# A change to a kernel

A Trainium2 kernel in raw Bass. Each change is traced through the code before it is run; then its result is given, and at the end why.

## The inputs

From the reference program:

~~~python
kernel_name = 'mk_macaron_d1_jaxref_r8_663ae5'
_drawn_inputs = setup_inputs
def setup_inputs(seed: int=0):
    np.random.seed(seed)
    _w = jnp.asarray
    def _L0_attn_setup():
        import jax, jax.numpy as jnp
        import numpy as np
        import math
        DIM_EMB = 128
        DIM_QK = 128
        DIM_V = 128
        NORM_FACT = 1.0 / math.sqrt(DIM_EMB)
        key = jax.random.key(seed)
        k0, k1, k2, k3 = jax.random.split(key, 4)
        x = jax.random.normal(k0, (4, 512, DIM_EMB), dtype=jnp.float32)
        s = 1.0 / math.sqrt(DIM_EMB)
        Wq = jax.random.uniform(k1, (DIM_QK, DIM_EMB), jnp.float32, -s, s)
        Wk = jax.random.uniform(k2, (DIM_QK, DIM_EMB), jnp.float32, -s, s)
        Wv = jax.random.uniform(k3, (DIM_V, DIM_EMB), jnp.float32, -s, s)
        return {'x': x, 'Wq': Wq, 'Wk': Wk, 'Wv': Wv}
    _L0_attn_in = _L0_attn_setup()
    def _L0_ffn_setup():
        import jax, jax.numpy as jnp
        import numpy as np
        TOP_K = 8
        key = jax.random.key(seed)
        ks = jax.random.split(key, 6)
        B, S, D, F, E = (2, 128, 128, 64, 64)
        x = jax.random.normal(ks[0], (B, S, D), dtype=jnp.float32)
        centroids = jax.random.normal(ks[1], (E, D), dtype=jnp.float32) * 0.05
        expert_biases = jnp.zeros((E,), dtype=jnp.float32)
        Ws_up = jax.random.normal(ks[2], (D, F), dtype=jnp.float32) / np.sqrt(D)
        Ws_down = jax.random.normal(ks[3], (F, D), dtype=jnp.float32) / np.sqrt(F)
        W_up = jax.random.normal(ks[4], (E, D, F), dtype=jnp.float32) / np.sqrt(D)
        W_down = jax.random.normal(ks[5], (E, F, D), dtype=jnp.float32) / np.sqrt(F)
        return {'x': x, 'centroids': centroids, 'expert_biases': expert_biases, 'Ws_up': Ws_up, 'Ws_down': Ws_down, 'W_up': W_up, 'W_down': W_down}
    _L0_ffn_in = _L0_ffn_setup()
    _d = {'L0_attn_x': _L0_attn_in['x'], 'L0_attn_Wq': _L0_attn_in['Wq'], 'L0_attn_Wk': _L0_attn_in['Wk'], 'L0_attn_Wv': _L0_attn_in['Wv'], 'L0_ffn_centroids': _L0_ffn_in['centroids'], 'L0_ffn_expert_biases': _L0_ffn_in['expert_biases'], 'L0_ffn_Ws_up': _L0_ffn_in['Ws_up'], 'L0_ffn_Ws_down': _L0_ffn_in['Ws_down'], 'L0_ffn_W_up': _L0_ffn_in['W_up'], 'L0_ffn_W_down': _L0_ffn_in['W_down']}
    _x0 = _d['L0_attn_x']
    _d['L0_attn_x'] = jax.random.normal(jax.random.fold_in(jax.random.key(seed), 1), (1, 2048, 128), dtype=_x0.dtype)
    del _x0
    return _d
def setup_inputs(seed=0):
    import zlib
    import numpy as np
    out = dict(_drawn_inputs(seed))
    spreads = {'L0_ffn_expert_biases': (0.0, 0.1)}
    factors = {}
    for name, (base, spread) in spreads.items():
        noise = np.random.default_rng([zlib.crc32(name.encode()), seed]).standard_normal(out[name].shape)
        drawn = base * np.exp(spread * noise) if base else spread * noise
        out[name] = jnp.asarray(drawn.astype(out[name].dtype))
    for name, factor in factors.items():
        out[name] = (out[name] * factor).astype(out[name].dtype)
    return out
~~~

## The kernel

This version passes the check below. Parts that the changes do not touch are left out, as marked.

~~~python
import itertools
from contextlib import ExitStack
import concourse.bass as bass
from concourse import mybir
F32 = mybir.dt.float32
F32R = mybir.dt.float32r
ALU = mybir.AluOpType
ACT = mybir.ActivationFunctionType
AX = mybir.AxisListType.X
P = 128
CH = 512
TPC = CH // P
EPS = 1e-5
TOP = 8
LAG = 5
NG, NGP = 4, 6
NH = 4
NB = 6
EARLY = 6
STORE = 30
GT = 2
# ... lines 22 to 27 stand in the diff
LAST_SHARE = (0, 0, 1, 3)
LOWEST = -3.4e38
TINY = 1e-15
def macaron_kernel(nc, x_d, wup_d, wdn_d, wsup_d, wsdn_d, cent_d, bias_d, wq_d, wk_d, wv_d, gates_d, out_d):
    T, D = x_d.shape
    E = cent_d.shape[1]
    F = wsup_d.shape[1]
    assert D == P and 2 * F == P and 2 * E == P and T % CH == 0
    NT = T // P
    NCH = T // CH
    PAIRS = E // 2
    UNITS = PAIRS + 1
    NQ = NT // GT
    GW = GT * P
    KB = T // CH
    NORM = 1.0 / float(D) ** 0.5
# ... lines 44 to 48 left out
    with ExitStack() as ctx:
        def sb(name, shape, dt=F32, stack=ctx):
            return stack.enter_context(nc.sbuf_tensor(name, shape, dt))
        def sem(name):
            return ctx.enter_context(nc.semaphore(name))
        x = sb("x", [P, NT, D])
        ident = sb("ident", [P, P])
        spread = sb("spread", [P, E], F32R)
        wup = [sb("wup_hi", [P, E * F], F32R), sb("wup_lo", [P, E * F], F32R)]
        wdn = [sb("wdn_hi", [P, PAIRS, D], F32R), sb("wdn_lo", [P, PAIRS, D], F32R)]
# ... lines 59 to 68 left out
        qT = [sb("qT_hi", [P, T], F32R), sb("qT_lo", [P, T], F32R)]
        kT = [sb("kT_hi", [P, T], F32R), sb("kT_lo", [P, T], F32R)]
# ... lines 71 to 75 left out
        bias = sb("bias", [P, E])
        mhalf = sb("mhalf", [P, TPC])
        eps = sb("eps", [P, 6])
# ... lines 79 to 83 left out
        stat = sb("stat", [P, 2, TPC, 6])
        mv = sb("mv", [P, 2, TPC, 2])
        rs = sb("rs", [P, 2, 4, TPC])
# ... lines 87 to 100 left out
        yT = sb("yT", [P, CH], F32, ffn)
        xn2 = sb("xn2", [P, TPC, D], F32, ffn)
        gpart = [sb("gpart_hi", [P, NGP, CH], F32R, ffn), sb("gpart_lo", [P, NGP, CH], F32R, ffn)]
# ... lines 104 to 114 left out
        bank = [ctx.enter_context(nc.psum_tensor(f"bank{i}", [P, CH], F32)) for i in range(4)]
        lrow = ctx.enter_context(nc.psum_tensor("lrow", [P, 4 * CH], F32))
        hid = [lrow[:, i * CH:(i + 1) * CH] for i in range(NH)]
        gate = [bank[3][:, :], bank[1][:, :]]
        yacc = [bank[0], bank[1]]
        mp, mq = bank[2], bank[3]
        tb, ob = [bank[2], bank[3]], [bank[0], bank[1]]
        s_x = [sem(f"x_in{c}") for c in range(NCH)]
        s_x0b = sem("x_in0_second_half")
        s_small, s_value, s_qk, s_bias = sem("small_in"), sem("value_in"), sem("qk_in"), sem("bias_in")
        s_eps, s_zero = sem("eps_made"), sem("cw_zeroed")
        j_out, j_aff, j_silu, j_hi, j_lo = (sem("shared_" + n) for n in ("and_aff", "aff_copied", "silu", "hi", "lo"))
        p_rec = sem("p_reciprocal")
        s_pad = sem("wsdn_pad_zeroed")
        f_xT, f_hi, f_lo, f_bias = (sem("first_" + n) for n in ("xT", "hi", "lo", "biased"))
        s_raw = [sem(f"raw_in{i}") for i in range(NR)]
        s_out = sem("out_stored")
        s_pool = sem("pool_step")
        s_id, s_spread = sem("ident_made"), sem("spread_made")
        s_wh, s_wl = sem("small_hi_made"), sem("small_lo_made")
        s_whi = sem("weight_piece_hi")
        s_w = sem("weight_piece_split")
        s_sel = sem("sel_piece_made")
        s_gates, s_gout = sem("gates_copied"), sem("gates_stored")
        s_wide = [sem(f"gates_spread{i}") for i in range(NB)]
        s_hid, s_gate = sem("hidden_ready"), sem("gate_ready")
        s_silu, s_gated = sem("silu_done"), sem("gated_done")
        s_ghi, s_glo, s_glop = sem("gated_hi_done"), sem("gated_lo_done_dve"), sem("gated_lo_done_pool")
        s_down = sem("down_done")
        s_dve = sem("dve_step")
# ... lines 145 to 155 stand in the diff
        wqT = [qT[h][:, 0:D] for h in range(2)]
        wkT = [qT[h][:, D:2 * D] for h in range(2)]
        def chunk(parts, c):
            return [a[:, c * CH:(c + 1) * CH] for a in parts]
        def proj_bank(c):
            return bank[c // 3][:, :] if c else mq[:, :]
        def values(c, h):
            return v[h][:, c * TPC:(c + 1) * TPC, :]
        def gate_bank(u, n):
            return bank[2][:, :] if n == NCH and u in (2, 4) else gate[(u + 1) % 2]
        def early_unit(u, n):
            return n % NCH == 0 and 1 <= u <= EARLY
        def nth_gated(u, n):
            return n * PAIRS + u
        def nth_spread(u, n):
            return n // NCH * EARLY + u - 1
        def landed(u, n):
            slot, last = (nth_gated(u, n) - 1) % NB, nth_gated(u, n) - 1
            return sum(not early_unit(w % PAIRS + 1, w // PAIRS) for w in range(slot, last + 1, NB))
        def slot_of(u, n):
            return (nth_gated(u, n) - 1) % NB
        def place(u, n):
            return n * PAIRS + u + n // NCH
        def unit_at(U):
            f, at = divmod(U, NCH * PAIRS + 1)
# ... lines 181 to 183 left out
        def joint(n):
            return n - n // NCH
# ... lines 186 to 192 left out
        def wait_low(eng, U):
            pool = on_pool(U)
            eng.wait_ge(s_glop if pool else s_glo, lows(U, pool))
# ... lines 196 to 264 left out
        def _(pool):
            steps = [0]
            def link(ins):
                steps[0] += 1
                ins.then_inc(s_pool, 1)
                pool.wait_ge(s_pool, steps[0])
            def rstd(k, n, stats, done):
# ... lines 272 to 327 left out
        def _(act):
            def silu_unit(u, n):
                U = place(u, n)
# ... lines 331 to 337 left out
                if n == NCH and u == EARLY:
                    wait_low(act, place(0, n))
                nc.scalar.activation(dst[0:m, :], hid[U % NH][0:m, :], ACT.Silu).then_inc(s_silu, 1)
            def hi_unit(u, n):
                U = place(u, n)
# ... lines 343 to 347 left out
                if U >= NGP:
                    act.wait_ge(s_down, U - NGP + 1)
                nc.scalar.copy(gpart[0][0:m, U % NGP, :], gated_at(U)[0:m, :]).then_inc(s_ghi, 1)
            def pro_hi(n):
                act.wait_ge(p_xT, n + 1)
                nc.scalar.copy(xnT[n // NCH][0][:, n % 2, :], mp[:, :]).then_inc(p_hi, 1)
            def joint_aff(n):
                act.wait_ge(j_out, joint(n))
                nc.scalar.copy(affT[:, :], mq[0:E, :]).then_inc(j_aff, 1)
            def joint_silu(n):
                nc.scalar.activation(mq[E:P, :], mq[E:P, :], ACT.Silu).then_inc(j_silu, 1)
            def joint_hi(n):
                act.wait_ge(j_silu, joint(n))
                nc.scalar.copy(shared[E:P, :], mq[E:P, :]).then_inc(j_hi, 1)
            def pro_sil(n):
# ... lines 363 to 365 left out
                    act.wait_ge(p_bias, n)
                dst = flat(sil) if n == NCH else mp[:, 0:TPC * E]
                nc.scalar.activation(dst, flat(aff[n // NCH]), ACT.Silu).then_inc(p_sil, 1)
            def pro_cwT(n):
                act.wait_ge(p_cwT, n + 1)
                if n % NCH == 0:
                    nc.scalar.copy(cwT[:, :], mp[:, :]).then_inc(p_cwr, 1)
                if n:
                    act.wait_ge(s_gout, 16 * n)
                nc.scalar.copy(gates[:, :], mp[0:E, :]).then_inc(s_gates, 1)
            def epi_y(n):
                act.wait_ge(s_down, place(PAIRS, n) + 1)
# ... lines 378 to 389 stand in the diff
            def epi_proj_hi(c):
                act.wait_ge(e_pr, c + 1)
                nc.scalar.copy(chunk(qT, c)[0], proj_bank(c)).then_inc(e_prhi, 1)
            def turned_hi():
                act.wait_ge(w_T, 1)
                nc.scalar.copy(qT[0][:, 0:2 * D], bank[1][:, 0:2 * D]).then_inc(w_hi, 1)
            def qk_hi():
                act.wait_ge(w_A, 1)
                nc.scalar.copy(wqk[0], bank[1][:, 2 * D:3 * D]).then_inc(w_Ahi, 1)
            def piece_hi(k):
                act.wait_ge(s_raw[k % NR], 16 * (k // NR + 1))
                nc.scalar.copy(piece(k, 0), raw[:, k % NR, :]).then_inc(s_whi, 1)
            def make_sel():
                cols = spread[:, 0:2 * EARLY].bitcast(F32).rearrange("p (i e) -> p i e", e=2)
                nc.scalar.copy(sel[:, :, :, :], cols.unsqueeze(3).to_broadcast([P, EARLY, 2, F])).then_inc(s_sel, 1)
            def first_hi(h):
                act.wait_ge((f_xT, p_xT)[h], 1)
                nc.scalar.copy(xnT[0][0][:, 0, h * GW:(h + 1) * GW], (mp, mq)[h][:, 0:GW]).then_inc((f_hi, p_hi)[h], 1)
            act.dma_start(x[:, 2:TPC, :], x_v[:, 0, GT:TPC, :]).then_inc(s_x0b, 16)
# ... lines 409 to 414 left out
            nc.scalar.copy(small[0][:, 0:E + F], raws[:, 0:E + F]).then_inc(s_wh, 1)
            act.wait_ge(p_st, 1)
            nc.scalar.activation(rs[:, 0, 0, :], mv[:, 0, :, 1], ACT.Sqrt, bias=eps[:, 0:1]).then_inc(p_rs, 1)
            nc.scalar.activation(eps[:, 2:3], eps[:, 0:1], ACT.Sigmoid)
            for f in range(2):
                for c in range(NCH):
                    n = f * NCH + c
                    if c == 0:
                        if f == 0:
# ... lines 424 to 427 left out
                            nc.scalar.copy(small[0][:, E + F:LOADED], raws[:, E + F:LOADED]).then_inc(s_wh, 1)
                            nc.scalar.copy(wsdn[0][:, :], rawd[:, :]).then_inc(s_wh, 1)
# ... lines 430 to 432 left out
                            nc.scalar.activation(flat(sil), bank[0][:, 0:TPC * E], ACT.Sigmoid).then_inc(p_sil, 1)
# ... lines 434 to 442 left out
                    for u in range(7 if n == NCH else min(c, 1), UNITS):
# ... lines 444 to 461 left out
                                pro_cwT(n + 1)
                        if c:
                            if u == LAG + 1:
                                epi_y(n - 1)
                            if f == 0 and u == 27:
                                epi_hi(c - 1)
                            if n == 1 and u == 31:
                                epi_proj_hi(0)
                        if n == 0 and u == 13:
                            turned_hi()
                        if n == 0 and u == 19:
# ... lines 473 to 488 stand in the diff
                if f == 0:
                    def exp_bank(t, j):
                        if j == 0:
                            act.wait_ge(a_mx, t + 1)
                        if t:
                            act.wait_ge(a_t, KB * (t - 1) + j + 1)
                        nc.scalar.activation(prow[:, j * CH:(j + 1) * CH], lrow[:, j * CH:(j + 1) * CH], ACT.Exp,
                                             bias=nmax[:, t % 2:t % 2 + 1], accum_out=psums[:, t, j:j + 1]).then_inc(a_exp, 1)
                    def turn_hi(t, q):
                        act.wait_ge(a_t, 4 * t + q + 1)
                        if t // GT >= 2 and t % GT == 0 and q == 0:
                            act.wait_ge(a_o, t // GT - 1)
                        nc.scalar.copy(pT[0][:, t // GT % 2, 4 * q:4 * q + 4, t % GT * P:(t % GT + 1) * P],
                                       tb[q % 2][:, :].rearrange("p (k n) -> p k n", n=P)).then_inc(a_thi, 1)
                    def o_copy(g):
# ... lines 504 to 506 left out
                        nc.scalar.copy(oT[0][:, :], ob[g % 2][:, 0:GW]).then_inc(a_oc, 1)
                    for t in range(NT):
# ... lines 509 to 542 left out
        def _(dve):
            steps = [0]
            def link(ins):
                steps[0] += 1
                ins.then_inc(s_dve, 1)
                dve.wait_ge(s_dve, steps[0])
            def gate_unit(u, n):
                U = place(u, n)
# ... lines 551 to 562 left out
                nc.vector.tensor_tensor(gated_at(U), a, b, ALU.mult).then_inc(s_gated, 1)
            def lo_unit(u, n):
                if not on_pool(place(u, n)):
                    low_part(nc.vector, place(u, n)).then_inc(s_glo, 1)
            def raw_stats(k, c, tiles):
                for i in tiles:
                    ins = nc.vector.bn_stats(stat[:, k, i, :], x[:, c * TPC + i, :])
                return ins
            def stats(k, c, done, tiles=range(TPC)):
                link(raw_stats(k, c, tiles))
                for i in range(TPC):
                    ins = nc.vector.bn_aggr(mv[:, k, i, :], stat[:, k, i, :])
                ins.then_inc(done, 1)
            def newton(k, ve, t, r):
                y = rs[:, k, 1, :]
                link(nc.vector.tensor_tensor(t, y, ve, ALU.mult))
                link(nc.vector.scalar_tensor_tensor(out=t, in0=t, scalar=-0.5, in1=y, op0=ALU.mult, op1=ALU.mult))
                link(nc.vector.scalar_tensor_tensor(out=r, in0=t, scalar=1.5, in1=y, op0=ALU.add, op1=ALU.mult))
            def normed(k, n, c, dst, ready, done, tiles):
                free = yacc[n % 2] if k else mp
                ve, t, r = (free[:, TPC * E + i * TPC:TPC * E + (i + 1) * TPC] for i in range(3))
                if 0 in tiles:
                    dve.wait_ge(ready, n + 1)
                    dve.wait_ge(e_y if k else s_gates, n + k)
                    if n == NCH + 1:
                        dve.wait_ge(s_gated, nth_gated(4, NCH))
                    link(nc.vector.tensor_scalar(ve, mv[:, k, :, 1], EPS, None, ALU.add))
                    newton(k, ve, t, r)
                for i in tiles:
                    nc.vector.scalar_tensor_tensor(out=dst[:, i, :], in0=x[:, c * TPC + i, :], scalar=mv[:, k, i, 0:1],
                                                   in1=r[:, i:i + 1].to_broadcast([P, D]), op0=ALU.subtract,
                                                   op1=ALU.mult).then_inc(done, 1)
            def attention_normed():
                dve.wait_ge(p_rs, NCH + 1)
                newton(0, *(rs[:, 0, i, :] for i in (0, 2, 3)))
# ... lines 598 to 609 stand in the diff
                nc.vector.tensor_tensor(lo, mp[:, :], hi.bitcast(F32), ALU.subtract).then_inc(p_lo, 1)
            def joint_lo(n):
                dve.wait_ge(j_hi, joint(n))
                nc.vector.tensor_tensor(shared[0:F, :], mq[F:P, :], shared[F:P, :].bitcast(F32), ALU.subtract).then_inc(j_lo, 1)
            def bc(ap):
                return ap.unsqueeze(1).to_broadcast([P, TPC, E])
            def pro_aff(n, step):
                f = n // NCH
                ps = mp[:, 0:TPC * E].rearrange("p (t e) -> p t e", e=E)
                if step == 0:
                    dve.wait_ge(p_aff, n + 1)
                    link(nc.vector.tensor_scalar(rec[:, :, :], ps, 0.0, 2 * TINY, ALU.is_ge, ALU.mult))
                    nc.vector.scalar_tensor_tensor(out=aff[f][:, :, :], in0=ps, scalar=TINY, in1=rec[:, :, :],
                                                   op0=ALU.subtract, op1=ALU.add).then_inc(p_affs, 1)
                else:
                    nc.vector.tensor_tensor(biased[f][:, :, :], ps, bc(bias[:, :]), ALU.add).then_inc(p_bias, 1)
            def reciprocal(n, half):
                dve.wait_ge(p_affs, n)
                some = slice(half * GT, (half + 1) * GT)
                nc.vector.reciprocal(rec[:, some, :], aff[n // NCH][:, some, :]).then_inc(p_rec, 1)
            def pro_top(n, step):
# ... lines 631 to 634 left out
                if step == 1:
                    dve.wait_ge(p_bias, n)
                    for i in range(TPC):
                        ins = nc.vector.max(top[:, i, :], b[:, i, :])
                    ins.then_inc(p_max, 1)
                if step == 2:
                    dve.wait_ge(p_max, n + 1)
                    for i in range(TPC):
                        ins = nc.vector.match_replace(rest[:, i, :], top[:, i, :], b[:, i, :], LOWEST)
# ... lines 644 to 649 left out
                    nc.vector.scalar_tensor_tensor(out=out, in0=rest[:, :, :], scalar=LOWEST, in1=other,
                                                   op0=ALU.is_equal, op1=ALU.mult).then_inc(p_top, 1)
            def first_normed():
                dve.wait_ge(p_rs, 1)
                link(nc.vector.reciprocal(rs[:, 0, 3, :], rs[:, 0, 0, :]))
                for i in range(TPC):
                    nc.vector.tensor_scalar(xn[0][:, i, :], x[:, i, :], mv[:, 0, i, 0:1],
                                            rs[:, 0, 3, i:i + 1], ALU.subtract, ALU.mult).then_inc(p_xn, 1)
            def first_lo(h):
                dve.wait_ge((f_hi, p_hi)[h], 1)
                hi, lo = (a[:, 0, h * GW:(h + 1) * GW] for a in xnT[0])
                nc.vector.tensor_tensor(lo, (mp, mq)[h][:, 0:GW], hi.bitcast(F32), ALU.subtract).then_inc((f_lo, p_lo)[h], 1)
            def first_top():
# ... lines 663 to 668 left out
                for i in range(TPC):
                    ins = nc.vector.max(top[:, i, :], b[:, i, :])
                ins.then_inc(p_max, 1)
                dve.wait_ge(p_max, 1)
                for i in range(TPC):
                    ins = nc.vector.match_replace(rest[:, i, :], top[:, i, :], b[:, i, :], LOWEST)
# ... lines 675 to 698 left out
            def epi_x(n, c):
                dve.wait_ge(e_yT, n + 1)
                nc.vector.tensor_tensor(x[:, c * TPC:(c + 1) * TPC, :], x[:, c * TPC:(c + 1) * TPC, :],
                                        mq[:, :].rearrange("p (t d) -> p t d", d=D), ALU.add).then_inc(e_x, 1)
            def epi_lo(c):
                dve.wait_ge(e_hi, c + 1)
                hi, lo = chunk(kT, c)
                nc.vector.tensor_tensor(lo, mq[:, :], hi.bitcast(F32), ALU.subtract).then_inc(e_lo, 1)
            def epi_proj_lo(c):
                dve.wait_ge(e_prhi, c + 1)
                hi, lo = chunk(qT, c)
                nc.vector.tensor_tensor(lo, proj_bank(c), hi.bitcast(F32), ALU.subtract).then_inc(e_prlo, 1)
# ... lines 711 to 716 left out
            def epi_stats(c):
                dve.wait_ge(e_x, c + 1)
                stats(1, c, e_st)
# ... lines 720 to 732 left out
            for f in range(2):
                for c in range(NCH):
# ... lines 735 to 757 left out
                    for u in range(5 if n == NCH else min(c, 1), UNITS):
# ... lines 759 to 789 left out
                        if c:
                            if u == 9:
                                epi_x(n - 1, c - 1)
                            if f == 0:
                                if u == 10:
                                    epi_stats(c - 1)
                                if u == 20:
                                    if c > 1:
                                        dve.wait_ge(e_v, c - 1)
                                    normed(1, c - 1, c - 1, xn2, e_rs, e_xn, (0, 1))
                                if u == 21:
                                    normed(1, c - 1, c - 1, xn2, e_rs, e_xn, (2, 3))
                                if u == 27:
                                    epi_lo(c - 1)
                                if u == 32 and c == 1:
                                    epi_proj_lo(0)
                        if n == 0 and u == 14:
                            turned_lo()
                        if n == 0 and u == 20:
                            qk_lo()
# ... lines 810 to 832 stand in the diff
                            dve.wait_ge(e_v, NCH)
                        dve.wait_ge(a_thi, 4 * t + q + 1)
                        at = (slice(None), t // GT % 2, slice(4 * q, 4 * q + 4), slice(t % GT * P, (t % GT + 1) * P))
                        nc.vector.tensor_tensor(pT[1][at], tb[q % 2][:, :].rearrange("p (k n) -> p k n", n=P),
                                                pT[0][at].bitcast(F32), ALU.subtract).then_inc(a_tlo, 1)
                    def inverse(g):
                        link(nc.vector.tensor_reduce(pinv[:, g % 2, :, 0], psums[:, GT * g:GT * (g + 1), :], AX, ALU.add))
                        link(nc.vector.reciprocal(pinv[:, g % 2, :, 1], pinv[:, g % 2, :, 0]))
                        link(nc.vector.tensor_scalar(pinv[:, g % 2, :, 0], pinv[:, g % 2, :, 1], NORM, None, ALU.mult))
                    def lo_o(g):
                        dve.wait_ge(a_oc, g + 1)
                        if g:
                            dve.wait_ge(a_oT, g)
                        nc.vector.tensor_tensor(oT[1][:, :], ob[g % 2][:, 0:GW], oT[0][:, :].bitcast(F32), ALU.subtract).then_inc(a_ol, 1)
                    def add_o(g):
# ... lines 848 to 850 left out
                        for i in range(GT):
                            ins = nc.vector.scalar_tensor_tensor(
                                out=x[:, GT * g + i, :], in0=ob[g % 2][:, GW + i * P:GW + (i + 1) * P],
                                scalar=pinv[:, g % 2, i, 0:1], in1=x[:, GT * g + i, :], op0=ALU.mult, op1=ALU.add)
                        ins.then_inc(a_x, 1)
# ... lines 856 to 904 left out
        def _(pe):
# ... lines 906 to 909 left out
            def up(u, n):
                U = place(u, n)
                if n == 0 and u and (u - 1) % (PAIRS // WP) == 0:
                    pe.wait_ge(s_w, 2 * ((u - 1) // (PAIRS // WP)) + 1)
# ... lines 914 to 919 left out
            def spread_gate(u, n):
                if early_unit(u, n):
                    if u > 2:
                        pe.wait_ge(s_gated, nth_gated(u - 2, n))
                    if u == 1:
                        pe.wait_ge(s_sel, n // NCH + 1)
                        if n:
                            pe.wait_ge(a_tlo, 4 * NT)
# ... lines 928 to 931 left out
                    one = sel[:, u - 1, :, :].rearrange("p e f -> p (e f)")
                    nc.tensor.matmul(gate_bank(u, n), one, cwT[:, :], start=True, stop=True).then_inc(s_gate, 1)
            def down(u, n):
                U = place(u, n)
                m = P if u else F
                if n == 0 and u and (u - 1) % (PAIRS // WP) == 0:
                    pe.wait_ge(s_w, 2 * ((u - 1) // (PAIRS // WP)) + 2)
                if U == 0:
                    pe.wait_ge(s_wl, 3)
                wait_low(pe, U)
                w = [a[:, u - 1, :] for a in wdn] if u else [a[0:F, :] for a in wsdn]
                g = [a[0:m, U % NGP, :] for a in gpart]
# ... lines 944 to 950 stand in the diff
                    pe.wait_ge(e_x, n - 1)
                else:
                    pe.wait_ge(s_gated, (n - 1) * PAIRS + EARLY)
                product(mq[:, :], [s[:, 0:E + F] for s in small], [a[:, n % 2, :] for a in xnT[n // NCH]]).then_inc(j_out, 1)
            def joint_turn(n):
                pe.wait_ge(j_aff, joint(n))
                for i in range(TPC):
                    ins = nc.tensor.transpose(mp[:, i * E:(i + 1) * E], affT[:, i * P:(i + 1) * P], ident[0:E, 0:E])
                ins.then_inc(p_aff, 1)
            def joint_down(n):
                if n == 1:
                    pe.wait_ge(w_Alo, 1)
                    pe.wait_ge(s_wl, 4)
                if n % NCH >= 2:
                    pe.wait_ge(e_y, n - 1)
                pe.wait_ge(j_lo, joint(n))
                y = yacc[n % 2][:, :]
                nc.tensor.matmul(y, wsdn_pad[:, :], shared[:, :], start=True, stop=False)
                nc.tensor.matmul(y, wsdn[0][:, :], shared[:, :], start=False, stop=False)
            def turn(src, ps, done):
                for i in range(TPC):
                    ins = nc.tensor.transpose(ps[:, i * P:(i + 1) * P], src[:, i * P:(i + 1) * P], ident[:, :])
                ins.then_inc(done, 1)
            def turn_tiles(src, ps, ready, n, done):
                for i in range(TPC):
                    pe.wait_ge(ready, TPC * n + i + 1)
                    ins = nc.tensor.transpose(ps[:, i * P:(i + 1) * P], src[:, i, :], ident[:, :])
                ins.then_inc(done, 1)
# ... lines 979 to 984 left out
            def pro_aff(n):
                pe.wait_ge(p_lo, n + 1)
                for i in range(TPC):
                    ins = product(mp[:, i * E:(i + 1) * E], [a[:, n % 2, i * P:(i + 1) * P] for a in xnT[n // NCH]], cen)
                ins.then_inc(p_aff, 1)
            def pro_cw(n):
# ... lines 991 to 993 left out
                else:
                    for i in range(TPC):
                        ins = nc.tensor.transpose(mp[0:E, i * P:(i + 1) * P], cw2[:, i, 0:E], ident[:, :])
                    ins.then_inc(p_cwT, 1)
            def epi_yT(n):
                pe.wait_ge(e_y, n + 1)
                pe.wait_ge(j_lo, joint(n + 1))
                if 0 < n < NCH:
                    pe.wait_ge(e_prlo, 1)
                    pe.wait_ge(e_lo, n)
                elif n == 0:
                    pe.wait_ge(s_gated, EARLY)
                else:
                    pe.wait_ge(e_x, n)
                turn(yT, mq, e_yT)
            def epi_xT(c):
                pe.wait_ge(j_lo, min(c + 2, NCH - 1))
                turn_tiles(xn2, mq, e_xn, c, e_xT)
            def epi_proj(c):
                pe.wait_ge(e_lo, c + 1)
                product(proj_bank(c), wqk, chunk(kT, c)).then_inc(e_pr, 1)
            def turn_weights():
                pe.wait_ge(s_qk, 16 * 2)
                pe.wait_ge(s_gated, EARLY)
                for i in range(2):
                    ins = nc.tensor.transpose(bank[1][:, i * D:(i + 1) * D], raw_qk[:, i * D:(i + 1) * D], ident[:, :])
                ins.then_inc(w_T, 1)
            def qk_weights():
                pe.wait_ge(w_lo, 1)
                product(bank[1][:, 2 * D:3 * D], wqT, wkT).then_inc(w_A, 1)
            def keep_warm(times):
                for _ in range(times):
                    nc.tensor.matmul(bank[1][:, 0:GW], ident[:, :], ident[:, :].unsqueeze(1).to_broadcast([P, GW // P, P]),
                                     start=True, stop=True)
            def logits(t, j):
                if t:
                    pe.wait_ge(a_exp, KB * (t - 1) + j + 1)
                if t % TPC == 0 and j == 0:
# ... lines 1032 to 1045 stand in the diff
                    pe.wait_ge(p_xn, i + 1)
                    ins = nc.tensor.transpose((mp, mq)[h][:, at:at + P], xn[0][:, i, :], ident[:, :])
                    if i % GT == GT - 1:
                        ins.then_inc((f_xT, p_xT)[h], 1)
            def first_aff():
                pe.wait_ge(s_wl, 1)
                for i in range(TPC):
                    pe.wait_ge((f_lo, p_lo)[i // GT], 1)
                    ins = product(bank[0][:, i * E:(i + 1) * E], [a[:, 0, i * P:(i + 1) * P] for a in xnT[0]], cen)
                ins.then_inc(p_aff, 1)
            def stay_awake(times):
                for _ in range(times):
                    nc.tensor.matmul(bank[1][:, 0:GW], ident[:, :], ident[:, :].unsqueeze(1).to_broadcast([P, GW // P, P]),
# ... lines 1059 to 1061 left out
            for f in range(2):
                for c in range(NCH):
# ... lines 1064 to 1075 left out
                    for u in range(LEADS[1] if n == NCH else min(c, 1), UNITS):
# ... lines 1077 to 1087 left out
                        elif c:
                            down(PAIRS - LAG + u, n - 1)
                            if u == LAG:
# ... lines 1091 to 1099 left out
                                pro_cw(n + 1)
                        if c:
                            if u == 8:
                                epi_yT(n - 1)
                            if f == 0:
                                if u == 26:
                                    epi_xT(c - 1)
                                if u == 30 and c == 1:
                                    epi_proj(0)
                        if n == 0 and u == 12:
                            turn_weights()
# ... lines 1111 to 1138 stand in the diff
                        pe.wait_ge(a_exp, KB * t + q + 1)
                        if 4 * t + q >= 2:
                            pe.wait_ge(a_tlo, 4 * t + q - 1)
                        if q == 0 and t == T_XT:
                            pe.wait_ge(p_lo, NCH + 1)
                        if q == 0 and t == T_AFF:
                            pe.wait_ge(p_bias, NCH)
                        turn(prow[:, q * CH:(q + 1) * CH], tb[q % 2], a_t)
                    def weigh(g, ks):
                        for k in ks:
                            if k == 0 and g < 2:
                                pe.wait_ge(e_prlo, NCH - 1 + g)
                                pe.wait_ge(e_v, NCH)
                            if k == 0 and g >= 2:
                                pe.wait_ge(a_x, g - 1)
                            if k % 4 == 0:
                                pe.wait_ge(a_tlo, 4 * (GT * g + GT - 1) + k // 4 + 1)
                            p = [a[:, g % 2, k, :] for a in pT]
                            o = ob[g % 2][:, 0:GW]
                            nc.tensor.matmul(o, v[0][:, k, :], p[1], start=(k == 0), stop=False)
                            nc.tensor.matmul(o, v[1][:, k, :], p[0], start=False, stop=False)
                            ins = nc.tensor.matmul(o, v[0][:, k, :], p[0], start=False, stop=(k == NT - 1))
                            if k == NT - 1:
                                ins.then_inc(a_o, 1)
                    def turn_o(g):
                        pe.wait_ge(a_ol, g + 1)
                        for i in range(GT):
                            ins = product(ob[g % 2][:, GW + i * D:GW + (i + 1) * D],
                                          [a[:, i * P:(i + 1) * P] for a in oT], wv)
                        ins.then_inc(a_oT, 1)
                    half = NT // GT
                    for t in range(NT):
                        g = t // GT
                        at = t % GT * half
                        for j, n_k in enumerate(SHARE if t < NT - 1 else LAST_SHARE):
# ... lines 1174 to 1176 left out
                            if j == KB - 1:
                                if t == 1:
                                    pe.wait_ge(e_prlo, 2)
# ... lines 1180 to 1248 left out
~~~

## The check

Each version is built for the chip and then run in the instruction-level simulator with its race detector on. The run must end, and the outputs must be finite and agree with the reference within bounds. A version can fail by a data race, a semaphore race, a deadlock, NaN or inf, wrong values, a read of memory that it has not written, or a refusal by the build. The simulator fills memory that was never written with NaN and refuses most reads of bytes that still belong to an earlier tile. The race detector takes semaphore waits and drains, with what follows from them, as order. Queue order serves between TensorE's matmuls and transposes, except in the row-tile case below; on another engine it does not order a compute instruction's write after an earlier compute instruction's read, whatever the distance. It also counts as data races, when nothing orders them, two engines on one PSUM bank and 32-partition quadrant, reads included; two matmuls from different row tiles of one tiling mode into one bank and quadrant; and two Pool instructions in which different Q7 cores both read or both write the same 16 partitions, the cores being counted from each operand's start partition. A wait on an engine's compute instruction covers its earlier compute instructions. Most reads of SBUF or PSUM bytes last written under another tensor's name are refused, padding included.

## Change 1, to the kernel above

~~~diff
--- before.py
+++ after.py
@@ -22,6 +22,7 @@
 PRE = 3
 FIRST = 12
 LEADS = (4, 7)
+ENDING = ((28, 0), (29, 0), (30, 0), (28, 1), (31, 0), (32, 0), (29, 1), (30, 1), (31, 1), (32, 1))
 WARM = 5
 T_XT, T_AFF = 12, 13
 SHARE = (0, 0, 1, 7)
@@ -145,11 +146,13 @@
         p_st, p_rs, p_xn, p_xT, p_hi, p_lo = (sem("p_" + n) for n in ("stats", "rstd", "xn", "xT", "hi", "lo"))
         p_aff, p_affs, p_bias, p_max, p_sil, p_top, p_w, p_inv, p_cw, p_cwT, p_cwr = (
             sem("p_" + n) for n in ("aff", "aff_read", "biased", "max", "sil", "top", "w", "inv", "cw", "cwT", "cwT_read"))
-        z_y, z_yT, z_x = (sem("z_" + n) for n in ("y", "yT", "x"))
+        z_x = sem("z_x")
         e_y, e_yT, e_x, e_st, e_rs, e_xn, e_xT, e_hi, e_lo = (
             sem("e_" + n) for n in ("y", "yT", "x", "stats", "rstd", "xn", "xT", "hi", "lo"))
         e_pr, e_prhi, e_prlo = sem("e_proj"), sem("e_proj_hi"), sem("e_proj_lo")
         e_vhi, e_v = sem("e_value_hi"), sem("e_value_lo")
+        h_ya, h_y, h_yb, h_yT, h_x, h_st, h_rs, h_xT, h_hi, h_lo = (
+            sem("half_" + n) for n in ("y_first", "y", "y_whole", "yT", "x", "stats", "rstd", "xT", "hi", "lo"))
         w_T, w_hi, w_lo, w_A, w_Ahi, w_Alo = (sem("w_" + n) for n in ("turned", "turned_hi", "turned_lo", "qk", "qk_hi", "qk_lo"))
         a_l, a_mx, a_exp, a_t, a_thi, a_tlo = (sem("a_" + n) for n in ("logits", "max", "exp", "pT", "pT_hi", "pT_lo"))
         a_o, a_oc, a_ol, a_oT, a_x = (sem("a_" + n) for n in ("o", "o_hi", "o_lo", "oT", "x"))
@@ -378,12 +381,24 @@
                 if n:
                     act.wait_ge(e_yT, n)
                 nc.scalar.mul(yT[:, :], yacc[n % 2][:, :], 0.5).then_inc(e_y, 1)
+            def last_y(n):
+                act.wait_ge(s_down, place(UNITS - LAG - 1, n) + 1)
+                act.wait_ge(e_yT, n)
+                nc.scalar.mul(yT[:, :], yacc[1][:, :], 0.5).then_inc(h_ya, 1)
             def last_rms():
                 nc.scalar.activation(eps[:, 4:5], eps[:, 0:1], ACT.Sqrt)
+                act.wait_ge(h_st, 1)
+                nc.scalar.activation(rs[:, 1, 0, 0:GT], mv[:, 1, 0:GT, 1], ACT.Sqrt, bias=eps[:, 0:1]).then_inc(h_rs, 1)
                 epi_proj_hi(1)
                 act.wait_ge(e_st, NCH)
-                nc.scalar.activation(rs[:, 1, 0, :], mv[:, 1, :, 1], ACT.Sqrt, bias=eps[:, 0:1]).then_inc(e_rs, 1)
+                nc.scalar.activation(rs[:, 1, 0, GT:TPC], mv[:, 1, GT:TPC, 1], ACT.Sqrt, bias=eps[:, 0:1]).then_inc(e_rs, 1)
                 nc.scalar.activation(eps[:, 5:6], eps[:, 0:1], ACT.Exp)
+            def last_hi():
+                k = chunk(kT, NCH - 1)[0]
+                act.wait_ge(h_xT, 1)
+                nc.scalar.copy(k[:, 0:GW], mq[:, 0:GW]).then_inc(h_hi, 1)
+                act.wait_ge(e_xT, NCH)
+                nc.scalar.copy(k[:, GW:CH], mp[:, 0:GW]).then_inc(e_hi, 1)
             def epi_hi(c):
                 act.wait_ge(e_xT, c + 1)
                 nc.scalar.copy(chunk(kT, c)[0], mq[:, :]).then_inc(e_hi, 1)
@@ -473,16 +488,11 @@
                             qk_hi()
                     if c == NCH - 1:
                         hi_unit(UNITS - 1, n)
+                        last_y(n)
                         if f == 0:
-                            epi_y(n)
                             last_rms()
-                            epi_hi(c)
+                            last_hi()
                 if f == 1:
-                    act.wait_ge(s_down, place(PAIRS, 2 * NCH - 1) + 1)
-                    act.wait_ge(e_yT, 2 * NCH - 1)
-                    for h in range(2):
-                        half = slice(h * GW, (h + 1) * GW)
-                        nc.scalar.mul(yT[:, half], yacc[1][:, half], 0.5).then_inc(z_y, 1)
                     act.wait_ge(z_x, 2)
                     act.dma_start(out_v[:, NCH - 1, GT:TPC, :], x[:, NT - GT:NT, :]).then_inc(s_out, 16)
                     act.wait_ge(s_out, 16 * (NCH + 1))
@@ -598,12 +608,38 @@
                 for i in range(TPC):
                     nc.vector.tensor_scalar(xn[1][:, i, :], x[:, i, :], mv[:, 0, i, 0:1],
                                             rs[:, 0, 3, i:i + 1], ALU.subtract, ALU.mult).then_inc(p_xn, 1)
-            def last_normed():
-                dve.wait_ge(e_rs, NCH)
-                link(nc.vector.reciprocal(rs[:, 1, 3, :], rs[:, 1, 0, :]))
-                for i in range(TPC):
+            def last_yb(h, n):
+                f = n // NCH
+                dve.wait_ge(h_ya, f + 1)
+                dve.wait_ge((h_y, s_down)[h], (f, place(PAIRS, n))[h] + 1)
+                half = yT[:, h * GW:(h + 1) * GW]
+                nc.vector.scalar_tensor_tensor(out=half, in0=(bank[0], mp)[h][:, 0:GW], scalar=0.5, in1=half,
+                                               op0=ALU.mult, op1=ALU.add).then_inc((h_yb, e_y)[h], 1)
+            def last_x(h, n, done):
+                dve.wait_ge((h_yT, e_yT)[h], (n // NCH, n)[h] + 1)
+                half = x[:, NT - TPC + h * GT:NT - TPC + (h + 1) * GT, :]
+                nc.vector.tensor_tensor(half, half, (mq, mp)[h][:, 0:GW].rearrange("p (t d) -> p t d", d=D),
+                                        ALU.add).then_inc(done, 1)
+            def last_stats(h, ready, count, done):
+                dve.wait_ge(ready, count)
+                tiles = range(h * GT, (h + 1) * GT)
+                link(raw_stats(1, NCH - 1, tiles))
+                for i in tiles:
+                    ins = nc.vector.bn_aggr(mv[:, 1, i, :], stat[:, 1, i, :])
+                ins.then_inc(done, 1)
+            def last_normed(h):
+                dve.wait_ge((h_rs, e_rs)[h], 1 + h * (NCH - 1))
+                tiles = slice(h * GT, (h + 1) * GT)
+                link(nc.vector.reciprocal(rs[:, 1, 3, tiles], rs[:, 1, 0, tiles]))
+                for i in range(h * GT, (h + 1) * GT):
                     nc.vector.tensor_scalar(xn2[:, i, :], x[:, NT - TPC + i, :], mv[:, 1, i, 0:1],
                                             rs[:, 1, 3, i:i + 1], ALU.subtract, ALU.mult).then_inc(e_xn, 1)
+            def last_lo(h):
+                dve.wait_ge((h_hi, e_hi)[h], 1 + h * (NCH - 1))
+                hi, lo = chunk(kT, NCH - 1)
+                half = slice(h * GW, (h + 1) * GW)
+                nc.vector.tensor_tensor(lo[:, half], (mq, mp)[h][:, 0:GW], hi[:, half].bitcast(F32),
+                                        ALU.subtract).then_inc((h_lo, e_lo)[h], 1)
             def pro_lo(n):
                 dve.wait_ge(p_hi, n + 1)
                 hi, lo = (a[:, n % 2, :] for a in xnT[n // NCH])
@@ -810,23 +846,28 @@
                     if c == NCH - 1:
                         lo_unit(UNITS - 1, n)
                         if f == 1:
-                            for h in range(2):
-                                dve.wait_ge(z_yT, h + 1)
-                                half = x[:, NT - TPC + h * GT:NT - TPC + (h + 1) * GT, :]
-                                nc.vector.tensor_tensor(half, half, (mq, mp)[h][:, 0:GW].rearrange("p (t d) -> p t d", d=D),
-                                                        ALU.add).then_inc(z_x, 1)
+                            last_yb(0, n)
+                            last_x(0, n, z_x)
+                            last_yb(1, n)
+                            last_x(1, n, z_x)
                         if f == 0:
-                            epi_x(n, c)
-                            epi_stats(c)
+                            last_yb(0, n)
+                            last_x(0, n, h_x)
+                            last_yb(1, n)
+                            last_stats(0, h_x, 1, h_st)
+                            last_x(1, n, e_x)
+                            last_stats(1, e_x, n + 1, e_st)
+                            dve.wait_ge(e_v, c)
+                            last_normed(0)
+                            last_normed(1)
                             max_bank(0, 0)
-                            dve.wait_ge(e_v, c)
-                            last_normed()
+                            last_lo(0)
                             max_bank(0, 1)
+                            last_lo(1)
                             max_bank(0, 2)
-                            epi_lo(c)
-                            epi_proj_lo(1)
                             link(max_bank(0, KB - 1))
                             row_max(0)
+                            epi_proj_lo(1)
                 if f == 0:
                     def turn_lo(t, q):
                         if t == 0 and q == 0:
@@ -944,7 +985,31 @@
                 y = yacc[n % 2][:, :]
                 nc.tensor.matmul(y, w[0], g[1], start=(U % (NCH * PAIRS + 1) == 0), stop=False)
                 nc.tensor.matmul(y, w[1], g[0], start=False, stop=False)
-                nc.tensor.matmul(y, w[0], g[0], start=False, stop=(u == UNITS - 1)).then_inc(s_down, 1)
+                nc.tensor.matmul(y, w[0], g[0], start=False, stop=(u == (UNITS - 1 if n % NCH < NCH - 1 else UNITS - LAG - 1))).then_inc(s_down, 1)
+            def down_half(u, n, h):
+                U = place(u, n)
+                if h == 0:
+                    wait_low(pe, U)
+                half = slice(h * GW, (h + 1) * GW)
+                w = [a[:, u - 1, :] for a in wdn]
+                g = [a[:, U % NGP, half] for a in gpart]
+                y = (bank[0], mp)[h][:, 0:GW]
+                nc.tensor.matmul(y, w[0], g[1], start=(u == UNITS - LAG), stop=False)
+                nc.tensor.matmul(y, w[1], g[0], start=False, stop=False)
+                ins = nc.tensor.matmul(y, w[0], g[0], start=False, stop=(u == UNITS - 1))
+                if h or u == UNITS - 1:
+                    ins.then_inc((h_y, s_down)[h], 1)
+            def turn_half(h, n):
+                pe.wait_ge((h_yb, e_y)[h], (n // NCH, n)[h] + 1)
+                for i in range(GT):
+                    at = (h * GT + i) * P
+                    ins = nc.tensor.transpose((mq, mp)[h][:, i * P:(i + 1) * P], yT[:, at:at + P], ident[:, :])
+                ins.then_inc((h_yT, e_yT)[h], 1)
+            def turn_tokens(h, done):
+                for i in range(GT):
+                    pe.wait_ge(e_xn, NT - TPC + h * GT + i + 1)
+                    ins = nc.tensor.transpose((mq, mp)[h][:, i * P:(i + 1) * P], xn2[:, h * GT + i, :], ident[:, :])
+                ins.then_inc(done, 1)
             def joint_product(n):
                 pe.wait_ge(p_lo, n + 1)
                 if n % NCH > 1:
@@ -1032,14 +1097,17 @@
                     pe.wait_ge(e_prlo, t // TPC + 1)
                 product(lrow[:, j * CH:(j + 1) * CH], [a[:, t * P:(t + 1) * P] for a in qT],
                         [a[:, j * CH:(j + 1) * CH] for a in kT]).then_inc(a_l, 1)
-            def last_logits():
-                q, k = [a[:, 0:P] for a in qT], chunk(kT, NCH - 1)
-                o = lrow[:, (KB - 1) * CH:KB * CH]
-                pe.wait_ge(e_hi, NCH)
+            def last_logits(h):
+                cols = slice(NT * P - CH + h * GW, NT * P - CH + (h + 1) * GW)
+                q, k = [a[:, 0:P] for a in qT], [a[:, cols] for a in kT]
+                o = lrow[:, cols]
+                pe.wait_ge((h_hi, e_hi)[h], 1 + h * (NCH - 1))
                 nc.tensor.matmul(o, q[1], k[0], start=True, stop=False)
                 nc.tensor.matmul(o, q[0], k[0], start=False, stop=False)
-                pe.wait_ge(e_lo, NCH)
-                nc.tensor.matmul(o, q[0], k[1], start=False, stop=True).then_inc(a_l, 1)
+                pe.wait_ge((h_lo, e_lo)[h], 1 + h * (NCH - 1))
+                ins = nc.tensor.matmul(o, q[0], k[1], start=False, stop=True)
+                if h:
+                    ins.then_inc(a_l, 1)
             def first_xT():
                 for i in range(TPC):
                     h, at = i // GT, i % GT * P
@@ -1111,28 +1179,29 @@
                         if n == 0 and u == 18:
                             qk_weights()
                     if c == NCH - 1:
-                        for u in range(UNITS - LAG, UNITS):
-                            down(u, n)
+                        for u, h in ENDING:
+                            if (u, h) == (UNITS - 4, 1):
+                                if f == 0:
+                                    pe.wait_ge(j_lo, joint(n + 1))
+                                    pe.wait_ge(e_prlo, 1)
+                                    pe.wait_ge(e_lo, c)
+                                else:
+                                    pe.wait_ge(e_x, 2 * NCH - 1)
+                                turn_half(0, n)
+                            down_half(u, n, h)
+                        if f == 1:
+                            turn_half(1, n)
                         if f == 0:
-                            pe.wait_ge(e_lo, c)
                             logits(0, 0)
-                        if f == 1:
-                            pe.wait_ge(e_x, 2 * NCH - 1)
-                            for h in range(2):
-                                pe.wait_ge(z_y, h + 1)
-                                for i in range(GT):
-                                    at = (h * GT + i) * P
-                                    ins = nc.tensor.transpose((mq, mp)[h][:, i * P:(i + 1) * P], yT[:, at:at + P], ident[:, :])
-                                ins.then_inc(z_yT, 1)
-                        if f == 0:
-                            epi_yT(n)
+                            turn_half(1, n)
                             epi_proj(1)
                             logits(0, 1)
+                            turn_tokens(0, h_xT)
                             logits(0, 2)
-                            keep_warm(2)
-                            epi_xT(c)
-                            keep_warm(2)
-                            last_logits()
+                            turn_tokens(1, e_xT)
+                            keep_warm(1)
+                            last_logits(0)
+                            last_logits(1)
                             keep_warm(3)
                 if f == 0:
                     def turn_p(t, q):
~~~

### Trace

1. Hunks in order.
- `ENDING`: ten (unit, half) pairs for units 28..32.
- Semaphores: `z_y`, `z_yT` removed, ten `h_*` added.
- ACT: `last_y` (bank[1] to yT), `last_rms` in two halves, `last_hi` (mq and mp to kT hi).
- ACT tail: `epi_y`, `epi_hi` and the f=1 `z_y` copies removed.
- DVE: `last_yb`, `last_x`, `last_stats`, `last_normed(h)`, `last_lo`, and a reordered tail.
- PE: `down` stops at unit 27 in the last chunk of each ffn. `down_half` (bank[0] or mp), `turn_half`, `turn_tokens`, `last_logits(h)` and a new tail.

2. Are the downs complete? NCH=4, PAIRS=32, UNITS=33, LAG=5. The main loop leaves 28..32 to the tail, as the removed `range(UNITS - LAG, UNITS)` shows. `ENDING` names each of these once per half, and half 1 always after half 0. `wait_low` runs only for h==0, and the same queue covers h==1. `s_down` rises once per unit at h=1, so n=3 ends at 129=place(32,3)+1 and n=7 at 258. `h_y` rises once per ffn at (32,0), reaching 1 and then 2. Both match `(f, place(PAIRS, n))[h] + 1`.

3. Can a gpart slot block? `hi_unit` for u=32 at n=3 is U=128 and waits `s_down` >= 123, which unit 122 (u=26, full down) gives. Nothing in the tail is needed, so there is no cycle. Slots of 28..32 are released in unit order by h=1.

4. Accumulation groups. bank[1]=yacc[1] gets units up to 27 with `stop` at UNITS-LAG-1=27 for n%4==3. Units 28..32 of chunk n-1, run during the next chunk, still stop at 32. bank[0] starts at (28,0) and mp at (28,1), in separate banks. The transposes into mq between them touch neither. The sum 0.5·bank[1] + 0.5·(bank[0] or mp) is the former 0.5·y.

5. Is bank[0] free at (28,0), n=3? yacc[0] of chunk 2 is read by `epi_y(2)`; PE waited `e_y` >= 3 in `epi_yT(2)`. `normed(1, 2, ...)` holds its scratch in bank[0] columns 256 up. PE passed `e_xn` up to 12 in `epi_xT(2)` at u=26, which is after those reads. At n=7 `epi_yT(6)` waits `e_y` >= 7, and k=1 normalisation does not run.

6. Is mp free at (28,1)? Its last reader for chunk 3 is the ACT gates copy in `pro_cwT`. `s_gates` leads through the gate store and the spread loads to `s_gated`, then hi, lo and `wait_low`. Some DMA lines are left out, but non-early units need the spread gates. Chunk 4's prologue sits in attention (`T_XT`, `T_AFF`), so it does not use mp in the tail of n=3. `gate_bank` takes bank[2] only at n=4.

7. Is mq free for `turn_half(0)`? At n=3 PE waits `j_lo` >= joint(4)=3, `e_prlo` >= 1, `e_lo` >= 3. These cover the joint lo read, the proj_bank(0) read and the chunk 2 lo read. At n=7 `e_x` >= 7 covers `epi_x(6)`, and `epi_yT(6)` had already waited for `j_lo` of joint(7).

8. Do values (`v`) use a bank the tail now writes? The code for `e_vhi` and `e_v` is left out. `turn_o` multiplies by `wv` after weighing and the DVE waits `e_v` before rewriting xn2. That points to v being a split of xn2, without PSUM. The wait `dve.wait_ge(e_v, c)` still precedes `last_normed(0)`.

9. ACT and DVE around yT. `last_y` waits `s_down` >= 124 (253 at n=7) and `e_yT` >= 3 (7), then reads bank[1]. `last_yb` waits `h_ya` >= f+1. `e_y` is now raised by ACT three times, then by DVE. Is that a semaphore race? DVE's fourth comes after `h_ya`, which ACT raises after `epi_y(2)`. ACT's fifth comes after f=1's downs and `e_yT` >= 4, itself after `e_y` >= 4. The increments are ordered.

10. x and statistics. `last_x(0)` needs `h_yT` 1 and reads mq while PE writes mp. `last_stats(0)` waits `h_x` 1; `last_x(1)` needs `e_yT` 4; `last_stats(1)` waits `e_x` 4. Old readers of `mv` tiles preceded `e_xn`, which reached DVE through `e_xT` and `e_hi` before `epi_lo(2)`. ACT reads mv tiles 0:2 while DVE writes 2:4, which are distinct bytes. The link waits before each aggregation.

11. Tail cycle at f=0. PE: `logits(0,0)`, `turn_half(1)` on `e_y` 4, `epi_proj(1)`, `logits(0,1)`, `turn_tokens(0)` on `e_xn` 13,14. ACT: `h_st`, `h_rs`, then `epi_proj_hi(1)` on `e_pr` 2, then `e_st` 4, `e_rs` 4. DVE: `last_normed(0)` needs only `h_rs`, `last_normed(1)` needs `e_rs` 4. PE reaches `epi_proj(1)` before needing `e_xn`, so nothing circles. `last_lo(0)` waits `h_hi`, which follows `h_xT`; PE reaches that without DVE's maxima.

12. Banks here. `epi_proj(1)` overwrites bank[0] after `last_yb(0)`, covered by PE's `h_yb` and `e_y` waits. `turn_tokens` overwrites mq and mp after `last_x` on each, covered by `e_xn` >= 13 and more. `keep_warm(1)` writes bank[1] after ACT's read, through `h_ya` and `h_yb`. ACT's hi read and DVE's lo read of one bank are ordered by `h_hi`/`e_hi`. ACT's mp read may run beside DVE's mq read, in different banks.

13. Is `logits(0,0)` still safe without its own `e_lo` wait? The `e_lo` >= 3 wait now stands before (29,1). hid slot 0 (U=128) has passed `wait_low`. `last_logits(h)` writes 256 columns of lrow's fourth bank; the second start clears bits, not data, after half 0 has finished. `a_l` rises once, to 4. Its `e_lo` >= 4 covers `last_lo(1)` before attention's `turn_p` rewrites mp or mq.

14. `epi_proj_lo(1)` now follows `row_max(0)`. It reads bank[0] late; the next visible bank[0] user after it is held by `pe.wait_ge(e_prlo, 2)` at t=1, and `weigh` waits for 3. Exp at t=0 needs only `a_mx`, so there is no deadlock.

15. f=1 tail: `turn_half(0)` on `h_yb` 2, `h_yT` 2, `z_x` 1; then `e_y` 8, `e_yT` 8, `z_x` 2. ACT's store waits `z_x` 2. Operands: `scalar_tensor_tensor` takes one PSUM input and writes fp32 SBUF, which is legal. No buffer grows, and the net eight added semaphores stay below the 256 on the core, of which some are reserved.

16. No fault was found. The riskiest new access is the (28,1) matmul into mp, closed by the gates chain ending in `wait_low`; next is the shared `e_y`, closed by `dve.wait_ge(h_ya, f + 1)`. What remains is the left-out lines, chiefly the values path and the prologue's use of mp. The forecast is a pass.

Verdict before the run: it passes the check (chance of passing: 85 in 100).

### Result

The version passed the check.

## Why change 1 passed

A near version failed with a data race:

~~~text
PsumBankConflict: PSUM bank conflict (core 0): PE WRITE(bank3) and the earlier Activation READ(bank3) both use PSUM bank 3, partitions 0-31, and nothing orders them: the earlier instruction is Activation instruction #325 and engine PE is only synchronized with Activation instructions through #323.
Prior Instruction I-2089 : ACT TensorCopy wait:S[half_xT]>=1 out=[dt.float32r@kT_hi_set+1536:[[2048, 128], [1, 256]]] in=[dt.float32@bank3_set:[[512, 128], [1, 256]]]  update:S[half_hi]++1
[cut]
~~~

From that version to this one:

~~~diff
--- before.py
+++ after.py
@@ -399,5 +399,5 @@
                 nc.scalar.copy(k[:, 0:GW], mq[:, 0:GW]).then_inc(h_hi, 1)
                 act.wait_ge(e_xT, NCH)
-                nc.scalar.copy(k[:, GW:CH], mq[:, GW:CH]).then_inc(e_hi, 1)
+                nc.scalar.copy(k[:, GW:CH], mp[:, 0:GW]).then_inc(e_hi, 1)
             def epi_hi(c):
                 act.wait_ge(e_xT, c + 1)
@@ -619,5 +619,5 @@
                 dve.wait_ge((h_yT, e_yT)[h], (n // NCH, n)[h] + 1)
                 half = x[:, NT - TPC + h * GT:NT - TPC + (h + 1) * GT, :]
-                nc.vector.tensor_tensor(half, half, mq[:, h * GW:(h + 1) * GW].rearrange("p (t d) -> p t d", d=D),
+                nc.vector.tensor_tensor(half, half, (mq, mp)[h][:, 0:GW].rearrange("p (t d) -> p t d", d=D),
                                         ALU.add).then_inc(done, 1)
             def last_stats(h, ready, count, done):
@@ -639,5 +639,5 @@
                 hi, lo = chunk(kT, NCH - 1)
                 half = slice(h * GW, (h + 1) * GW)
-                nc.vector.tensor_tensor(lo[:, half], mq[:, half], hi[:, half].bitcast(F32),
+                nc.vector.tensor_tensor(lo[:, half], (mq, mp)[h][:, 0:GW], hi[:, half].bitcast(F32),
                                         ALU.subtract).then_inc((h_lo, e_lo)[h], 1)
             def pro_lo(n):
@@ -1004,11 +1004,10 @@
                 for i in range(GT):
                     at = (h * GT + i) * P
-                    ins = nc.tensor.transpose(mq[:, at:at + P], yT[:, at:at + P], ident[:, :])
+                    ins = nc.tensor.transpose((mq, mp)[h][:, i * P:(i + 1) * P], yT[:, at:at + P], ident[:, :])
                 ins.then_inc((h_yT, e_yT)[h], 1)
             def turn_tokens(h, done):
                 for i in range(GT):
                     pe.wait_ge(e_xn, NT - TPC + h * GT + i + 1)
-                    at = (h * GT + i) * P
-                    ins = nc.tensor.transpose(mq[:, at:at + P], xn2[:, h * GT + i, :], ident[:, :])
+                    ins = nc.tensor.transpose((mq, mp)[h][:, i * P:(i + 1) * P], xn2[:, h * GT + i, :], ident[:, :])
                 ins.then_inc(done, 1)
             def joint_product(n):
~~~

The easiest place to break is the tail of chunk 3. ACT's `last_hi` and DVE's `last_lo(0)` read the first turned half after `turn_tokens(0, h_xT)`, while PE goes on to `turn_tokens(1, e_xT)`. PE's only wait there is `pe.wait_ge(e_xn, NT - TPC + h * GT + i + 1)`, 15 and 16, raised by `last_normed(1)`, which stands before `last_lo(0)`. Nothing makes PE wait for `h_hi` or `h_lo` first. What keeps it right is `(mq, mp)[h][:, 0:GW]`: half 1 is turned into bank[2], half 0 into bank[3].

The near version put both halves into columns of `mq`. Its message names ACT's copy after `half_xT`, reading 256 columns of `bank3_set` and raising `half_hi`, against a PE write of bank3. The PE instruction is not printed; it is likely the first transpose of `turn_tokens(1, e_xT)`. Disjoint columns do not help: the check and the PSUM page both count conflicts by bank and quadrant.

In this version mp's earlier DVE reader, `last_x(1)`, precedes `last_normed` on DVE, so `e_xn` >= 15 covers it. PE returns to these banks in attention after `last_logits` has waited `e_hi` and `e_lo` 4.

On a chip. No chip run of this version is shown, and a pass in the simulator leaves that open.

The trace in hindsight. The forecast was right. Step 12 comes nearest: it covers the overwrites by `e_xn` and sets ACT's mp read and DVE's mq read in different banks. It never tests PE's `turn_tokens(1, e_xT)` against ACT's and DVE's reads of half 0, the pair that the near version trips on, and step 16 ranks the (28,1) matmul first instead. Step 6 rests partly on left-out DMA lines and step 8 on a guess about `v`. The pass shows that the simulator found no conflict in the values path or the prologue's use of mp; it does not confirm the reasons given.

To carry over. When a drained PSUM tile is split into halves so that PE can refill one while ACT or DVE reads the other, check that the halves lie in different banks or different 32-partition quadrants, or that PE waits for those readers; disjoint columns of one bank and quadrant are not enough.
